# A change to a kernel

A Trainium2 kernel in raw Bass. Each change is traced through the code before it is run; then its result is given, and at the end why.

## The inputs

From the reference program:

~~~python
kernel_name = 'mk_sandwich_d2_jaxref_r8_be8f3e'
~~~

The reference program's inputs, by name, type and shape:

~~~text
L0_attn_x: float32 [4, 1024, 128]
L0_attn_Wqkv: float32 [384, 128]
L0_attn_Wout: float32 [128, 128]
L0_ffn_w_ln1: float32 [128]
L0_ffn_Wq: float32 [128, 1024]
L0_ffn_Wkva: float32 [128, 48]
L0_ffn_Wkvb: float32 [16, 512]
L0_ffn_Wo: float32 [1024, 128]
L0_ffn_w_ln2: float32 [128]
L0_ffn_Wgate: float32 [128, 8]
L0_ffn_expert_bias: float32 [8]
L0_ffn_Wg: float32 [8, 128, 64]
L0_ffn_Wu: float32 [8, 128, 64]
L0_ffn_Wd: float32 [8, 64, 128]
L0_ffn_sWg: float32 [1, 128, 64]
L0_ffn_sWu: float32 [1, 128, 64]
L0_ffn_sWd: float32 [1, 64, 128]
L1_attn_w_qkv: float32 [128, 384]
L1_ffn_U1: float32 [128, 32]
L1_ffn_V1: float32 [32, 512]
L1_ffn_b1: float32 [512]
L1_ffn_U2: float32 [512, 32]
L1_ffn_V2: float32 [32, 128]
L1_ffn_b2: float32 [128]
~~~

## The kernel

This version passes the check below. Parts that the changes do not touch are left out, as marked.

~~~python
from contextlib import ExitStack
import concourse.bass as bass
from concourse import mybir
import numpy as np
P = 128
F32 = mybir.dt.float32
BF16 = mybir.dt.bfloat16
ALU = mybir.AluOpType
ACT = mybir.ActivationFunctionType
AX_X = mybir.AxisListType.X
BATCH, T, C = 4, 1024, 128
TOK = BATCH * T
TILES = TOK // P
CH = 512
CT = CH // P
HALVES = T // CH
# ... lines 17 to 25 left out
BASE = 1
# ... lines 27 to 32 left out
RANK, DFF = 32, 512
# ... lines 34 to 66 left out
def build(nc, ins, consts, out):
    stack = ExitStack()
    with stack:
# ... lines 70 to 72 left out
        def sem(name):
            phase_sems.append(nc.alloc_semaphore(name=name))
            nc.sync.sem_inc(phase_sems[-1], BASE)
            return phase_sems[-1]
# ... lines 77 to 97 left out
        x_res = sb("x_res", [P, TILES, C])
# ... lines 99 to 103 left out
        FOLDED = ("wq_nope", "wkvb_z", "wo_nope")
        TABLES = ("cos_q", "sin_q", "cos_k", "sin_k")
        w_sb = {n: sb("w_" + n, list(a.shape)) for n, a in consts.items() if n not in FOLDED + TABLES}
        wabs = sb("wabs", [C, NQ // 2, 2, LAT, QUAD])
        wout_m = sb("wout_m", [P, 2, C])
        ps = stack.enter_context(nc.psum_tensor("ps", [P, 8, UNIT], F32))
# ... lines 110 to 125 left out
        def work(*shape, dt=F32, parts=P):
            n = int(np.prod(shape))
            words = n if dt == F32 else (n + 1) // 2
            a = area[0:parts, area_at[0]:area_at[0] + words]
            area_at[0] += words
            assert area_at[0] <= 24576
            if dt != F32:
                a = a.bitcast(dt)
            names = "abcde"[:len(shape)]
            if len(shape) > 1:
                a = a.rearrange("p (" + " ".join(names) + ") -> p " + " ".join(names),
                                **{k: v for k, v in zip(names[1:], shape[1:])})
            return a
# ... lines 139 to 145 left out
        with nc.Block() as block:
            @block.sync
            def _(sp):
                sp.dma_start(x_res[:, :, :], ins["x"].rearrange("b (t p) c -> p (b t) c", p=P)).then_inc(ld_w, 16)
                for n, w in w_sb.items():
                    sp.dma_start(w[tuple(slice(None) for _ in w.shape)], consts[n]).then_inc(ld_w, 16)
                sp.wait_ge(ld_w, 16 * (1 + len(w_sb)) + BASE)
# ... lines 153 to 166 left out
            def _(pe):
                pe.wait_ge(ld_w, 16 * (1 + len(w_sb)) + BASE)
# ... lines 169 to 191 left out
        def tiles_of(res, b, u):
            return res[:, bass.ds((b * HALVES + u) * CT, CT), :]
        class Norm:
            def __init__(self, name):
# ... lines 196 to 203 left out
                self.s_out = sem(name + "_out")
            def stats(self, dve, b, u, src):
                dve.wait_ge(self.s_ve, 2 * b + BASE)
                for t in range(CT):
                    i = nc.vector.bn_stats(self.bn[:, u, t, :], src[:, t, :])
                i.then_inc(self.s_bn, 1)
                wait_alone(dve, self.s_bn, 2 * b + u + 1)
                for t in range(CT):
                    i = nc.vector.bn_aggr(self.mv[:, u, t, :], self.bn[:, u, t, :])
                i.then_inc(self.s_mv, 1)
            def inverse(self, pool, b, u):
                wait_alone(pool, self.s_mv, 2 * b + u + 1, (self.s_out, 2 * b))
                nc.gpsimd.tensor_scalar(self.ve[:, u, :], self.mv[:, u, :, 1], EPS, None, ALU.add).then_inc(self.s_ve, 1)
                pool.wait_ge(self.s_ve, 2 * b + u + 1 + BASE)
                nc.gpsimd.tensor_tensor(self.rstd[:, u, :], self.ve[:, u, :], minus_half[:, :], ALU.pow)\
                    .then_inc(self.s_rstd, 1)
            def apply(self, dve, b, u, src, dst):
                dve.wait_ge(self.s_rstd, 2 * b + u + 1 + BASE)
                for t in range(CT):
                    i = nc.vector.tensor_scalar(dst[:, t, :], src[:, t, :], self.mv[:, u, t, 0:1],
                                                self.rstd[:, u, t:t + 1], ALU.subtract, ALU.mult)
                i.then_inc(self.s_out, 1)
        class RootMean:
            def __init__(self, name):
# ... lines 228 to 235 left out
                self.s_out = sem(name + "_out")
            def squares(self, act, b, u, src):
# ... lines 238 to 244 left out
            def inverse(self, pool, b, u):
                wait_alone(pool, self.s_ms, 2 * b + u + 1, (self.s_out, 2 * b))
                nc.gpsimd.tensor_scalar(self.ve[:, u, :], self.ms[:, u, :], EPS, None, ALU.add).then_inc(self.s_ve, 1)
                pool.wait_ge(self.s_ve, 2 * b + u + 1 + BASE)
                nc.gpsimd.tensor_tensor(self.rinv[:, u, :], self.ve[:, u, :], minus_half[:, :], ALU.pow)\
                    .then_inc(self.s_rinv, 1)
            def apply(self, act, b, u, src, dst, dst_free):
                wait_alone(act, self.s_rinv, 2 * b + u + 1, dst_free)
                for t in range(CT):
                    i = nc.scalar.activation(dst[:, t, :], src[:, t, :], ACT.Copy, scale=self.rinv[:, u, t:t + 1])
                i.then_inc(self.s_out, 1)
        def transpose_chunk(bank, src):
# ... lines 257 to 262 stand in the diff
            xn = work(2, CT, C)
            xnT = work(2, CH)
            rest = work(2, 2, CH)
            parts = work(2, 2, 3, CH, dt=BF16)
            v_pad = work(2, CT, HEADS, VW)
            s_pad = sem(name + "_pad")
            s_T = sem(name + "_T")
            s_xT = sem(name + "_xT")
# ... lines 271 to 277 left out
            s_st = [sem(name + f"_st{u}") for u in range(2)]
            with nc.Block() as block:
                @block.vector
                def _(dve):
# ... lines 282 to 284 left out
                    with dve.Fori(0, BATCH) as b:
                        for u in range(2):
                            norm.stats(dve, b, u, tiles_of(x_res, b, u))
                        for u in range(2):
                            dve.wait_ge(s_T, 2 * b + BASE)
                            norm.apply(dve, b, u, tiles_of(x_res, b, u), xn[:, u, :, :])
                        for u in range(2):
# ... lines 292 to 297 left out
                            dve.wait_ge(s_st[u], 16 * 7 * b + BASE)
# ... lines 299 to 312 left out
                def _(pe):
                    with pe.Fori(0, BATCH) as b:
                        for u in range(2):
                            pe.wait_ge(norm.s_out, 2 * b + u + 1 + BASE)
                            pe.wait_ge(s_xT, 2 * b + BASE)
                            transpose_chunk(u, xn[:, u, :, :]).then_inc(s_T, 1)
                        for u in range(2):
                            pe.wait_ge(s_xT, 2 * b + u + 1 + BASE)
# ... lines 321 to 330 left out
                def _(act):
                    with act.Fori(0, BATCH) as b:
                        for u in range(2):
                            act.wait_ge(s_T, 2 * b + u + 1 + BASE)
                            act.wait_ge(s_v, 2 * b + BASE)
                            nc.scalar.activation(xnT[:, u, :], ps[:, u, :], ACT.Copy).then_inc(s_xT, 1)
                        for u in range(2):
                            act.wait_ge(s_st[u], 16 * 7 * b + BASE)
# ... lines 339 to 347 left out
                def _(sp):
                    sp.wait_ge(s_pad, 2 + BASE)
                    with sp.Fori(0, BATCH) as b:
                        for u in range(2):
                            sp.wait_ge(s_vp, 2 * b + u + 1 + BASE)
                            sp.dma_start(
                                v8_d[bass.ds(b * T + u * CH, CH), :].rearrange("(t p) w -> p t w", p=P),
                                v_pad[:, u, :, :, :].rearrange("p t h w -> p t (h w)")).then_inc(s_st[u], 16)
                            sp.wait_ge(s_p3, 4 * b + 2 * u + 2 + BASE)
                            for s, d in enumerate((q8_d, k8_d)):
                                for part in range(3):
                                    sp.dma_start(
                                        d[bass.ds(b * NQ, NQ), :, part, :, :, u * CH:(u + 1) * CH]
                                        .rearrange("n a d h t -> n a (d h) t"),
                                        parts[:, u, s, part, :]).then_inc(s_st[u], 16)
                    for u in range(2):
                        sp.wait_ge(s_st[u], 16 * 7 * BATCH + BASE)
# ... lines 365 to 727 left out
        def finish_heads8(name, wo):
            area_at[0] = 0
            norm = Norm(name + "ln")
# ... lines 731 to 736 left out
            s_T = sem(name + "_T")
# ... lines 738 to 741 left out
            s_y = sem(name + "_y")
            s_yc = sem(name + "_yc")
            s_res = sem(name + "_res")
            s_nr = sem(name + "_nr")
            with nc.Block() as block:
                @block.sync
                def _(sp):
                    with sp.Fori(0, BATCH) as b:
                        for u in range(2):
                            sp.wait_ge(s_T, 4 * 2 * b + BASE)
# ... lines 752 to 755 left out
                def _(pe):
                    pe.sem_inc(s_rd, 0) if False else None
                    with pe.Fori(0, BATCH) as b:
                        for u in range(2):
                            pe.wait_ge(s_ld[u], 16 * (b + 1) + BASE)
                            for t in range(CT):
# ... lines 762 to 765 left out
                                i.then_inc(s_T, 1)
                        if wo is not None:
# ... lines 768 to 771 left out
                            for u in range(2):
# ... lines 773 to 777 left out
                                i.then_inc(s_y, 1)
                @block.scalar
                def _(act):
                    if wo is not None:
                        with act.Fori(0, BATCH) as b:
                            for u in range(2):
                                act.wait_ge(s_T2, 2 * b + u + 1 + BASE)
                                act.wait_ge(s_y, 2 * b + BASE)
                                nc.scalar.activation(onT[:, u, :], ps[:, 2 + u, :], ACT.Copy).then_inc(s_c2, 1)
                            for u in range(2):
                                act.wait_ge(s_y, 2 * b + u + 1 + BASE)
                                act.wait_ge(s_res, 2 * b + BASE)
                                nc.scalar.activation(y[:, u, :, :].rearrange("p a b -> p (a b)"), ps[:, 4 + u, :],
                                                     ACT.Copy).then_inc(s_yc, 1)
# ... lines 792 to 797 left out
                def _(dve):
                    dve.sem_inc(s_on, 2)
                    with dve.Fori(0, BATCH) as b:
                        for u in range(2):
                            if wo is not None:
                                dve.wait_ge(s_T2, 2 * b + BASE)
                            else:
                                dve.wait_ge(norm.s_out, 2 * b + BASE)
                            for t in range(CT):
                                dve.wait_ge(s_T, 8 * b + 4 * u + t + 1 + BASE)
# ... lines 808 to 820 left out
                        for u in range(2):
                            src = (y if wo is not None else on)[:, u, :, :]
                            norm.apply(dve, b, u, src, src)
                            dve.wait_ge(norm.s_out, 2 * b + u + 1 + BASE)
                            nc.vector.tensor_tensor(tiles_of(x_res, b, u), tiles_of(x_res, b, u), src, ALU.add)\
                                .then_inc(s_res, 1)
        def project_latent():
            name = "pl"
            area_at[0] = 0
            norm = Norm(name + "ln")
            rms = RootMean(name + "rm")
            xr = work(2, CT, C)
            xrT = work(2, CH)
            JOBS = 7
# ... lines 835 to 837 left out
            rest = work(JOBS, CH)
# ... lines 839 to 845 left out
            s_T = sem(name + "_T")
            s_xT = sem(name + "_xT")
# ... lines 848 to 857 left out
            s_st = [sem(f"{name}_st{j}") for j in range(JOBS)]
            tab = {True: ("cos_k", "sin_k"), False: ("cos_q", "sin_q")}
            def job(b, u, j):
                return b * 2 * JOBS + u * JOBS + j, (u * JOBS + j) % 2, (MD if j == 6 else P), j not in (4, 5)
            def stores(j):
                return 6 if j == JOBS - 1 else 3
# ... lines 864 to 879 stand in the diff
            with nc.Block() as block:
                @block.vector
                def _(dve):
                    nc.vector.memset(v_pad, 0.0).then_inc(s_pad, 1)
                    dve.wait_ge(s_pad, 1 + BASE)
                    nc.vector.memset(v_pad[:, :, :, LAT:LAT + 1], 1.0).then_inc(s_pad, 1)
                    dve.sem_inc(s_cs, 2)
                    dve.wait_ge(s_tab, 16 * len(TABLES) + BASE)
                    def statistics(b, u):
                        norm.stats(dve, b, u, tiles_of(x_res, b, u))
                    def apply(b, u):
                        dve.wait_ge(rms.s_out, 2 * b + BASE)
                        dve.wait_ge(s_xst[u], 16 * b + BASE)
                        norm.apply(dve, b, u, tiles_of(x_res, b, u), xx[:, u, :, :])
# ... lines 894 to 898 left out
                    def jobs(b, u, ahead):
                        dve.wait_ge(s_v, 2 * b + u + 1 + BASE)
                        dve.wait_ge(s_vst[u], 16 * b + BASE)
                        nc.vector.tensor_copy(v_pad[:, u, :, 0:LAT],
                                              ps[:, 2 + u, 0:CT * LAT].rearrange("p (t r) -> p t r", t=CT))\
                            .then_inc(s_vp, 1)
                        for j in range(JOBS):
                            n, r, rows, rot = job(b, u, j)
                            dve.wait_ge(s_mm, n + 1 + JOBS + BASE)
                            if rot:
                                dve.wait_ge(s_val, n + BASE)
                                cs, sn = tab[j == 6]
                                nc.vector.tensor_tensor(t_cos[0:rows, r, :], ps[0:rows, 4 + 2 * r, :],
                                                        table[cs][:, u * CH:(u + 1) * CH], ALU.mult)
                                nc.vector.tensor_tensor(t_sin[0:rows, r, :], ps[0:rows, 5 + 2 * r, :],
                                                        table[sn][:, u * CH:(u + 1) * CH], ALU.mult)\
                                    .then_inc(s_cs, 1)
                            else:
                                dve.wait_ge(s_r1, n + 1 + BASE)
                                nc.vector.tensor_copy(val[:, j, :], ps[:, 4 + 2 * r, :]).then_inc(s_cs, 1)
# ... lines 919 to 925 stand in the diff
                    run_chunks(dve, jobs, (statistics, apply), drain)
                @block.gpsimd
                def _(pool):
                    pool.sem_inc(rms.s_go, 1)
                    pool.sem_inc(s_val, 1)
                    pool.sem_inc(s_r1, JOBS)
                    def first_rest(b, u, j):
# ... lines 933 to 935 left out
                        nc.gpsimd.tensor_tensor(rest[0:rows, j, :], val[0:rows, j, :],
                                                parts[0:rows, j, 0, :], ALU.subtract).then_inc(s_r1, 1)
                    def jobs(b, u, ahead):
                        for j in range(JOBS):
                            n, r, rows, rot = job(b, u, j)
                            if rot:
                                wait_alone(pool, s_cs, n + 1 + 2, (s_r1, n + 1))
                                nc.gpsimd.tensor_tensor(val[0:rows, j, :], t_cos[0:rows, r, :],
                                                        t_sin[0:rows, r, :], ALU.add).then_inc(s_val, 1)
                            else:
                                pool.wait_ge(s_cs, n + 1 + 2 + BASE)
                                pool.wait_ge(s_val, n + 1 + BASE)
                                pool.sem_inc(s_val, 1)
                            old = behind(u, j, 1)
# ... lines 950 to 956 stand in the diff
                @block.tensor
                def _(pe):
                    pe.sem_inc(s_mm, JOBS)
                    def turn(b, u):
                        pe.wait_ge(rms.s_out, 2 * b + u + 1 + BASE)
                        pe.wait_ge(s_xT, 2 * b + BASE)
                        transpose_chunk(u, xr[:, u, :, :]).then_inc(s_T, 1)
                    def jobs(b, u, ahead):
                        pe.wait_ge(s_xT, 2 * b + u + 1 + BASE)
                        pe.wait_ge(s_vp, 2 * b + BASE)
                        for t in range(CT):
                            i = nc.tensor.matmul(ps[:, 2 + u, t * LAT:(t + 1) * LAT],
                                                 xrT[:, u, t * P:(t + 1) * P], w_sb["wkva"][:, 0:LAT],
                                                 start=True, stop=True)
                        i.then_inc(s_v, 1)
                        for j in range(JOBS):
                            n, r, rows, rot = job(b, u, j)
                            pe.wait_ge(s_cs, n + 1 + BASE)
                            if j < 4:
                                wa, wb = w_sb["wq_rope"][:, j, :], w_sb["wq_rope_sw"][:, j, :]
                            elif j < 6:
                                wa = wabs[:, j - 4, :, :, :].rearrange("p a b c -> p (a b c)")
                            else:
                                wa, wb = w_sb["wkva"][:, :], w_sb["wkva_sw"][:, :]
                            i = nc.tensor.matmul(ps[0:rows, 4 + 2 * r, :], wa, xrT[:, u, :], start=True, stop=True)
                            if rot:
                                i = nc.tensor.matmul(ps[0:rows, 5 + 2 * r, :], wb, xrT[:, u, :],
# ... lines 984 to 990 stand in the diff
                        act.wait_ge(norm.s_out, 2 * b + u + 1 + BASE)
                        rms.squares(act, b, u, xx[:, u, :, :])
                    def apply(b, u):
                        rms.apply(act, b, u, xx[:, u, :, :], xr[:, u, :, :], (s_T, 2 * b))
                    def copy_turned(b, u):
                        act.wait_ge(s_T, 2 * b + u + 1 + BASE)
                        act.wait_ge(s_mm, JOBS * (2 * b + u) + BASE)
                        nc.scalar.activation(xrT[:, u, :], ps[:, u, :], ACT.Copy, scale=w_sb["ln1"][:, 0:1])\
                            .then_inc(s_xT, 1)
                    def second_part(b, u, j):
                        n, r, rows, rot = job(b, u, j)
                        act.wait_ge(s_r1, n + 1 + JOBS + BASE)
                        nc.scalar.activation(parts[0:rows, j, 1, :], rest[0:rows, j, :], ACT.Copy)\
                            .then_inc(s_p2, 1)
                    def jobs(b, u, ahead):
                        for j in range(JOBS):
                            n, r, rows, rot = job(b, u, j)
                            act.wait_ge(s_val, n + 2 + BASE)
                            act.wait_ge(s_st[j], 16 * stores(j) * (2 * b + u) + BASE)
                            nc.scalar.activation(parts[0:rows, j, 0, :], val[0:rows, j, :], ACT.Copy)\
                                .then_inc(s_p1, 1)
# ... lines 1012 to 1018 stand in the diff
                    sp.wait_ge(s_pad, 2 + BASE)
                    sp.sem_inc(s_p3, JOBS)
                    for n in TABLES:
                        sp.dma_start(table[n], consts[n]).then_inc(s_tab, 16)
                    def store_xx(b, u):
                        sp.wait_ge(norm.s_out, 2 * b + u + 1 + BASE)
                        sp.dma_start(xx_d[bass.ds(b * T + u * CH, CH), :].rearrange("(t p) c -> p t c", p=P),
                                     xx[:, u, :, :]).then_inc(s_xst[u], 16)
                    def jobs(b, u, ahead):
                        sp.wait_ge(s_vp, 2 * b + u + 1 + BASE)
                        sp.dma_start(vm_d[bass.ds(b * T + u * CH, CH), :].rearrange("(t p) w -> p t w", p=P),
                                     v_pad[:, u, :, :]).then_inc(s_vst[u], 16)
                        tok = slice(u * CH, (u + 1) * CH)
                        for j in range(JOBS):
                            n, r, rows, rot = job(b, u, j)
                            wait_alone(sp, s_p3, n + 1 + JOBS)
                            if j < 4:
                                for part in range(3):
                                    sp.dma_start(qm_d[bass.ds(b * NQ + j, 1), part, LAT:MD, :, tok]
                                                 .rearrange("n r h t -> (n r h) t"),
                                                 parts[:, j, part, :]).then_inc(s_st[j], 16)
                            elif j < 6:
                                for part in range(3):
                                    sp.dma_start(qm_d[bass.ds(b * NQ + 2 * (j - 4), 2), part, 0:LAT, :, tok]
                                                 .rearrange("n r h t -> n (r h) t"),
                                                 parts[:, j, part, :]).then_inc(s_st[j], 16)
                            else:
                                for t in range(6):
                                    sp.dma_start(kterm_d[t // 2][bass.ds(b, 1), (t % 2) * MD:(t % 2 + 1) * MD, tok]
# ... lines 1048 to 1054 stand in the diff
                    for j in range(JOBS):
                        sp.wait_ge(s_st[j], 16 * stores(j) * 2 * BATCH + BASE)
        x2_res = v_buf[:, :, :].rearrange("p a b -> p (a b)").rearrange("p (t c) -> p t c", c=C)
        def finish_latent():
            name = "fl"
            area_at[0] = 0
            oT = work(2, NQ, CH)
            rden = work(2, CT, HEADS)
            on = work(2, CT, 2 * P)
            onT = work(2, 2, CH)
# ... lines 1065 to 1067 left out
            s_T = sem(name + "_T")
# ... lines 1069 to 1072 left out
            s_y = sem(name + "_y")
            s_x2 = sem(name + "_x2")
            with nc.Block() as block:
                @block.sync
                def _(sp):
                    with sp.Fori(0, BATCH) as b:
                        for u in range(2):
                            sp.wait_ge(s_T, 8 * b + BASE)
# ... lines 1081 to 1088 left out
                def _(pe):
                    with pe.Fori(0, BATCH) as b:
                        for u in range(2):
                            pe.wait_ge(s_ld[u], 16 * (b + 1) + BASE)
                            for t in range(CT):
# ... lines 1094 to 1097 left out
                                i.then_inc(s_T, 1)
# ... lines 1099 to 1106 left out
                        for u in range(2):
# ... lines 1108 to 1114 left out
                            i.then_inc(s_y, 1)
                @block.scalar
                def _(act):
                    with act.Fori(0, BATCH) as b:
                        for u in range(2):
                            for half in range(2):
                                act.wait_ge(s_T2, 4 * b + 2 * u + half + 1 + BASE)
                                act.wait_ge(s_y, 2 * b + BASE)
# ... lines 1123 to 1125 left out
                def _(dve):
                    dve.sem_inc(s_on, 2)
                    with dve.Fori(0, BATCH) as b:
                        for u in range(2):
                            dve.wait_ge(s_T2, 4 * b + BASE)
                            for t in range(CT):
                                dve.wait_ge(s_T, 8 * b + 4 * u + t + 1 + BASE)
# ... lines 1133 to 1139 left out
                        for u in range(2):
                            dve.wait_ge(s_y, 2 * b + u + 1 + BASE)
                            dve.wait_ge(s_xx[u], 16 * (b + 1) + BASE)
                            nc.vector.tensor_tensor(
                                tiles_of(x2_res, b, u), ps[:, 6 + u, :].rearrange("p (t c) -> p t c", c=C),
                                xx[:, u, :, :], ALU.add).then_inc(s_x2, 1)
        def experts():
            name = "me"
            area_at[0] = 0
            norm = Norm(name + "ln")
            rms = RootMean(name + "rm")
            GP = PAIRS + 1
# ... lines 1152 to 1161 left out
            hT = work(2, GP, CH)
            ffn = work(2, CT, C)
            s_T = sem(name + "_T")
            s_xT = sem(name + "_xT")
# ... lines 1166 to 1174 left out
            s_h = sem(name + "_h")
# ... lines 1176 to 1178 left out
            s_res = sem(name + "_res")
            GATE = 12
            with nc.Block() as block:
# ... lines 1182 to 1217 left out
                def _(pe):
                    with pe.Fori(0, BATCH) as b:
# ... lines 1220 to 1238 left out
                        for u in range(2):
                            pe.wait_ge(s_cc, 2 * b + u + 1 + BASE)
                            for j in range(GP):
# ... lines 1242 to 1244 left out
                                pe.wait_ge(s_h, n + 1 + BASE)
# ... lines 1246 to 1253 left out
                        for u in range(2):
                            pe.wait_ge(s_hc, PAIRS * (2 * b + u + 1) + BASE)
                            pe.wait_ge(s_h, GP * (2 * b + u + 1) + 2 + BASE)
# ... lines 1257 to 1264 left out
                def _(dve):
                    dve.sem_inc(s_h, 2)
                    def gate(b, u):
                        c = [GATE * (2 * b + u)]
                        def step(i):
                            i.then_inc(s_g, 1)
                            c[0] = c[0] + 1
                            dve.wait_ge(s_g, c[0] + BASE)
# ... lines 1273 to 1300 left out
                        nc.vector.tensor_reduce(red[:, u, :], comb[:, u, :, :], AX_X, ALU.add).then_inc(s_gs, 1)
# ... lines 1302 to 1307 left out
                    with dve.Fori(0, BATCH) as b:
# ... lines 1309 to 1311 left out
                        for u in range(2):
                            dve.wait_ge(s_z, 2 * b + BASE)
                            for j in range(GP):
# ... lines 1315 to 1318 left out
                                nc.vector.tensor_tensor(hT[0:rows, u, j, :], ps[0:rows, 4 + r, :],
                                                        silu[0:rows, r, :], ALU.mult).then_inc(s_h, 1)
                                if j < PAIRS:
                                    dve.wait_ge(s_h, n + 1 + 2 + BASE)
# ... lines 1323 to 1325 left out
                        for u in range(2):
                            dve.wait_ge(s_z, 2 * b + u + 1 + BASE)
                            dve.wait_ge(s_res, 2 * b + BASE)
                            nc.vector.tensor_tensor(ffn[:, u, :, :],
                                                    ps[:, 6 + u, :].rearrange("p (t c) -> p t c", c=C),
                                                    tiles_of(x2_res, b, u), ALU.add).then_inc(s_ff, 1)
                            dve.wait_ge(s_ff, 2 * b + u + 1 + BASE)
                            norm.stats(dve, b, u, ffn[:, u, :, :])
                        for u in range(2):
                            norm.apply(dve, b, u, ffn[:, u, :, :], ffn[:, u, :, :])
                            dve.wait_ge(norm.s_out, 2 * b + u + 1 + BASE)
                            nc.vector.tensor_tensor(tiles_of(x_res, b, u), tiles_of(x_res, b, u), ffn[:, u, :, :],
                                                    ALU.add).then_inc(s_res, 1)
        def low_rank_ffn():
            name = "lf"
            area_at[0] = 0
# ... lines 1342 to 1361 stand in the diff
            s_st = [sem(f"{name}_st{u}") for u in range(2)]
# ... lines 1363 to 1460 stand in the diff
        project_heads8("p0", w_sb["wq0"][:, :], w_sb["wk0"][:, :], w_sb["wv0"][:, :])
        end_phase()
        attention("a0", 8.0 ** -0.5, latent=False, has_max=False, clip=True)
        end_phase()
        finish_heads8("f0", w_sb["wout0"][:, :])
# ... lines 1466 to 1482 left out
def lay_out(inputs):
# ... lines 1484 to 1486 left out
    w0, w1 = a["L0_attn_Wqkv"].T, a["L1_attn_w_qkv"]
# ... lines 1488 to 1500 left out
    wkvb = a["L0_ffn_Wkvb"].reshape(LAT, HEADS, 32)
    z = np.zeros((32, HEADS, P), f)
    for h in range(HEADS):
        z[:, h, (h % 8) * LAT:(h % 8 + 1) * LAT] = wkvb[:, h].T
    c["wkvb_z"] = z
    c["wo_nope"] = a["L0_ffn_Wo"].reshape(HEADS, 64, C)[:, 0:32].transpose(1, 0, 2)
    c["ln1"] = a["L0_ffn_w_ln1"].reshape(C, 1)
    c["ln2"] = a["L0_ffn_w_ln2"].reshape(C, 1)
    c["wgate"] = a["L0_ffn_Wgate"]
    c["bias"] = np.broadcast_to(a["L0_ffn_expert_bias"], (P, EXPERTS))
    c["wg"] = np.concatenate([a["L0_ffn_Wg"], a["L0_ffn_sWg"]]).transpose(1, 0, 2).reshape(C, -1)
    c["wu"] = np.concatenate([a["L0_ffn_Wu"], a["L0_ffn_sWu"]]).transpose(1, 0, 2).reshape(C, -1)
# ... lines 1513 to 1520 stand in the diff
    cos, sin = np.repeat(np.cos(ang), 2, 0), np.repeat(np.sin(ang), 2, 0)
    sin[0::2] = -sin[0::2]
    c["cos_q"], c["sin_q"] = np.repeat(cos, QUAD, 0), np.repeat(sin, QUAD, 0)
    c["cos_k"] = np.concatenate([np.ones((LAT, T), f), cos])
    c["sin_k"] = np.concatenate([np.zeros((LAT, T), f), sin])
    e = np.arange(EXPERTS)
    c["earlier"] = np.broadcast_to((e[None, :] < e[:, None]).astype(f).reshape(-1), (P, EXPERTS * EXPERTS))
    c["spread"] = np.repeat(np.eye(EXPERTS, dtype=f), INNER, axis=1)
    return {k: np.ascontiguousarray(v) for k, v in c.items()}
def kernel(**inputs):
# ... lines 1531 to 1536 left out
    for n, v in lay_out(inputs).items():
        arrays["in_" + n] = v
        consts[n] = nc.dram_tensor("in_" + n, v.shape, F32, kind="ExternalInput").ap()
# ... lines 1540 to 1542 left out
~~~

## The check

Each version is built for the chip and then run in the instruction-level simulator with its race detector on. The run must end, and the outputs must be finite and agree with the reference within bounds. A version can fail by a data race, a semaphore race, a deadlock, NaN or inf, wrong values, a read of memory that it has not written, or a refusal by the build. The simulator fills memory that was never written with NaN and refuses most reads of bytes that still belong to an earlier tile.

## Change 1, to the kernel above

~~~diff
--- before.py
+++ after.py
@@ -257,6 +257,18 @@
             for t in range(CT):
                 i = nc.tensor.transpose(ps[:, bank, t * P:(t + 1) * P], src[:, t, :], identity[:, :])
             return i
+        def run_chunks(eng, body, front=(), rest=None):
+            for step in front:
+                step(0, 0)
+            with eng.Fori(0, BATCH - 1) as b:
+                body(b, 0, (b, 1))
+                body(b, 1, (b + 1, 0))
+                if rest is not None:
+                    rest(b)
+            body(BATCH - 1, 0, (BATCH - 1, 1))
+            body(BATCH - 1, 1, None)
+            if rest is not None:
+                rest(BATCH - 1)
         def project_heads8(name, wq, wk, wv):
             area_at[0] = 0
             norm = Norm(name + "ln")
@@ -864,16 +876,6 @@
             def behind(u, j, d):
                 at = u * JOBS + j - d
                 return divmod(at, JOBS) if 0 <= at < 2 * JOBS else None
-            def run_chunks(eng, jobs, front, rest):
-                for step in front:
-                    step(0, 0)
-                with eng.Fori(0, BATCH - 1) as b:
-                    jobs(b, 0, (b, 1))
-                    jobs(b, 1, (b + 1, 0))
-                    rest(b)
-                jobs(BATCH - 1, 0, (BATCH - 1, 1))
-                jobs(BATCH - 1, 1, None)
-                rest(BATCH - 1)
             def step_ahead(j, ahead, at):
                 if ahead is not None and j in at:
                     at[j](*ahead)
@@ -919,7 +921,7 @@
                             old = behind(u, j, 3)
                             if old is not None:
                                 third_part(b, *old)
-                            step_ahead(j, ahead, {0: statistics, 2: apply})
+                            step_ahead(j, ahead, {0: statistics, 1: apply})
                     def drain(b):
                         for d in (3, 2, 1):
                             third_part(b, 1, JOBS - d)
@@ -950,7 +952,7 @@
                             if old is not None:
                                 first_rest(b, *old)
                             step_ahead(j, ahead, {0: lambda b, u: norm.inverse(pool, b, u),
-                                                  3: lambda b, u: rms.inverse(pool, b, u)})
+                                                  2: lambda b, u: rms.inverse(pool, b, u)})
                     run_chunks(pool, jobs, (lambda b, u: norm.inverse(pool, b, u),
                                             lambda b, u: rms.inverse(pool, b, u)),
                                lambda b: first_rest(b, 1, JOBS - 1))
@@ -984,7 +986,7 @@
                                                      start=True, stop=True)
                             i.then_inc(s_mm, 1)
                             step_ahead(j, ahead, {5: turn})
-                    run_chunks(pe, jobs, (turn,), lambda b: None)
+                    run_chunks(pe, jobs, (turn,))
                 @block.scalar
                 def _(act):
                     def squares(b, u):
@@ -1012,7 +1014,7 @@
                             old = behind(u, j, 1)
                             if old is not None:
                                 second_part(b, *old)
-                            step_ahead(j, ahead, {2: squares, 4: apply, 5: copy_turned})
+                            step_ahead(j, ahead, {1: squares, 3: apply, 5: copy_turned})
                     run_chunks(act, jobs, (squares, apply, copy_turned), lambda b: second_part(b, 1, JOBS - 1))
                 @block.sync
                 def _(sp):
@@ -1048,7 +1050,7 @@
                                                  .rearrange("n r t -> (n r) t"),
                                                  parts[0:MD, j, KTERM[t], :]).then_inc(s_st[j], 16)
                             step_ahead(j, ahead, {0: store_xx})
-                    run_chunks(sp, jobs, (store_xx,), lambda b: None)
+                    run_chunks(sp, jobs, (store_xx,))
                     for u in range(2):
                         sp.wait_ge(s_vst[u], 16 * BATCH + BASE)
                         sp.wait_ge(s_xst[u], 16 * BATCH + BASE)
@@ -1342,20 +1344,19 @@
             norm = Norm(name + "a")
             norm2 = Norm(name + "b")
             FB = DFF // P
+            w1 = work(DFF)
+            w2 = work(FB, C)
             xn = work(2, CT, C)
             xnT = work(2, CH)
-            pT = work(2, CH)
             hT = work(2, FB, CH)
-            qT = work(2, CH)
             y = work(2, CT, C)
+            h_bank0, y_bank0 = 2, 6
+            s_fold = sem(name + "_fold")
+            s_w = sem(name + "_w")
             s_T = sem(name + "_T")
             s_xT = sem(name + "_xT")
-            s_p = sem(name + "_p")
-            s_pc = sem(name + "_pc")
             s_h = sem(name + "_h")
             s_gl = sem(name + "_gl")
-            s_q = sem(name + "_q")
-            s_qc = sem(name + "_qc")
             s_y = sem(name + "_y")
             s_yb = sem(name + "_yb")
             s_res = sem(name + "_res")
@@ -1363,98 +1364,93 @@
             with nc.Block() as block:
                 @block.vector
                 def _(dve):
-                    with dve.Fori(0, BATCH) as b:
-                        for u in range(2):
-                            norm.stats(dve, b, u, tiles_of(x_res, b, u))
-                        for u in range(2):
-                            dve.wait_ge(s_T, 2 * b + BASE)
-                            norm.apply(dve, b, u, tiles_of(x_res, b, u), xn[:, u, :, :])
-                        for u in range(2):
-                            dve.wait_ge(s_p, 2 * b + u + 1 + BASE)
-                            dve.wait_ge(s_h, 2 * FB * b + BASE)
-                            nc.vector.tensor_copy(pT[0:RANK, u, :], ps[0:RANK, 2, :]).then_inc(s_pc, 1)
-                        for u in range(2):
-                            dve.wait_ge(s_q, 2 * b + u + 1 + BASE)
-                            dve.wait_ge(s_y, 2 * b + BASE)
-                            nc.vector.tensor_copy(qT[0:RANK, u, :], ps[0:RANK, 5, :]).then_inc(s_qc, 1)
-                        for u in range(2):
-                            dve.wait_ge(s_y, 2 * b + u + 1 + BASE)
-                            dve.wait_ge(s_res, 2 * b + BASE)
-                            nc.vector.tensor_tensor(y[:, u, :, :],
-                                                    ps[:, 6 + u, :].rearrange("p (t c) -> p t c", c=C),
-                                                    w_sb["b2"][:, :].unsqueeze(1).to_broadcast([P, CT, C]), ALU.add)\
-                                .then_inc(s_yb, 1)
-                            dve.wait_ge(s_yb, 2 * b + u + 1 + BASE)
-                            norm2.stats(dve, b, u, y[:, u, :, :])
-                        for u in range(2):
-                            norm2.apply(dve, b, u, y[:, u, :, :], y[:, u, :, :])
-                            dve.wait_ge(norm2.s_out, 2 * b + u + 1 + BASE)
-                            nc.vector.tensor_tensor(tiles_of(x_res, b, u), tiles_of(x_res, b, u), y[:, u, :, :],
-                                                    ALU.add).then_inc(s_res, 1)
+                    dve.sem_inc(s_yb, 1)
+                    dve.wait_ge(s_fold, 1 + BASE)
+                    nc.vector.tensor_copy(w1, ps[:, h_bank0, :])
+                    nc.vector.tensor_copy(w2.rearrange("p f c -> p (f c)"), ps[:, h_bank0 + 1, :]).then_inc(s_w, 1)
+                    def front(b, u):
+                        norm.stats(dve, b, u, tiles_of(x_res, b, u))
+                        dve.wait_ge(s_T, 2 * b + BASE)
+                        norm.apply(dve, b, u, tiles_of(x_res, b, u), xn[:, u, :, :])
+                    def body(b, u, ahead):
+                        if not isinstance(b, int):
+                            front(b + 1, u)
+                        dve.wait_ge(s_y, 2 * b + u + 2 + BASE)
+                        dve.wait_ge(s_res, 2 * b + BASE)
+                        nc.vector.tensor_tensor(y[:, u, :, :],
+                                                ps[:, y_bank0 + u, :].rearrange("p (t c) -> p t c", c=C),
+                                                w_sb["b2"][:, :].unsqueeze(1).to_broadcast([P, CT, C]), ALU.add)\
+                            .then_inc(s_yb, 1)
+                        dve.wait_ge(s_yb, 2 * b + u + 2 + BASE)
+                        norm2.stats(dve, b, u, y[:, u, :, :])
+                        norm2.apply(dve, b, u, y[:, u, :, :], y[:, u, :, :])
+                        dve.wait_ge(norm2.s_out, 2 * b + u + 1 + BASE)
+                        nc.vector.tensor_tensor(tiles_of(x_res, b, u), tiles_of(x_res, b, u), y[:, u, :, :],
+                                                ALU.add).then_inc(s_res, 1)
+                    run_chunks(dve, body, (front, lambda b, u: front(0, 1)))
                 @block.gpsimd
                 def _(pool):
-                    with pool.Fori(0, BATCH) as b:
-                        for u in range(2):
-                            norm.inverse(pool, b, u)
-                        for u in range(2):
-                            norm2.inverse(pool, b, u)
+                    def body(b, u, ahead):
+                        if not isinstance(b, int):
+                            norm.inverse(pool, b + 1, u)
+                        norm2.inverse(pool, b, u)
+                    run_chunks(pool, body, (lambda b, u: norm.inverse(pool, 0, 0),
+                                            lambda b, u: norm.inverse(pool, 0, 1)))
                 @block.tensor
                 def _(pe):
-                    with pe.Fori(0, BATCH) as b:
-                        for u in range(2):
-                            pe.wait_ge(norm.s_out, 2 * b + u + 1 + BASE)
-                            pe.wait_ge(s_xT, 2 * b + BASE)
-                            transpose_chunk(u, xn[:, u, :, :]).then_inc(s_T, 1)
-                        for u in range(2):
-                            pe.wait_ge(s_xT, 2 * b + u + 1 + BASE)
-                            pe.wait_ge(s_pc, 2 * b + u + BASE)
-                            nc.tensor.matmul(ps[0:RANK, 2, :], w_sb["u1"][:, :], xnT[:, u, :], start=True, stop=True)\
-                                .then_inc(s_p, 1)
-                        for u in range(2):
-                            pe.wait_ge(s_pc, 2 * b + u + 1 + BASE)
+                    pe.sem_inc(s_h, FB)
+                    pe.sem_inc(s_y, 1)
+                    nc.tensor.matmul(ps[:, h_bank0, :], w_sb["u1t"][:, :], w_sb["v1"][:, :], start=True, stop=True)
+                    for f in range(FB):
+                        i = nc.tensor.matmul(ps[:, h_bank0 + 1, f * C:(f + 1) * C], w_sb["u2t"][:, f * P:(f + 1) * P],
+                                             w_sb["v2"][:, :], start=True, stop=True)
+                    i.then_inc(s_fold, 1)
+                    def turn(b, u):
+                        pe.wait_ge(norm.s_out, 2 * b + u + 1 + BASE)
+                        pe.wait_ge(s_xT, 2 * b + BASE)
+                        transpose_chunk(u, xn[:, u, :, :]).then_inc(s_T, 1)
+                    def body(b, u, ahead):
+                        pe.wait_ge(s_xT, 2 * b + u + 1 + BASE)
+                        for f in range(FB):
+                            pe.wait_ge(s_gl, FB * (2 * b + u) + f + 1 + BASE)
+                            nc.tensor.matmul(ps[:, h_bank0 + f, :], w1[:, f * P:(f + 1) * P], xnT[:, u, :],
+                                             start=True, stop=True).then_inc(s_h, 1)
+                        if ahead is not None:
+                            turn(*ahead)
+                        pe.wait_ge(s_yb, 2 * b + u + BASE)
+                        pe.wait_ge(s_gl, FB * (2 * b + u + 2) + BASE)
+                        for t in range(CT):
                             for f in range(FB):
-                                n = 2 * FB * b + FB * u + f
-                                pe.wait_ge(s_gl, n + 1 + BASE)
-                                nc.tensor.matmul(ps[:, 3 + f % 2, :], w_sb["v1"][:, f * P:(f + 1) * P],
-                                                 pT[0:RANK, u, :], start=True, stop=True).then_inc(s_h, 1)
-                        for u in range(2):
-                            pe.wait_ge(s_qc, 2 * b + u + BASE)
-                            pe.wait_ge(s_gl, FB * (2 * b + u + 1) + 2 + BASE)
-                            for f in range(FB):
-                                i = nc.tensor.matmul(ps[0:RANK, 5, :], w_sb["u2"][:, f, :], hT[:, u, f, :],
+                                i = nc.tensor.matmul(ps[:, y_bank0 + u, t * P:(t + 1) * P],
+                                                     hT[:, u, f, t * P:(t + 1) * P], w2[:, f, :],
                                                      start=(f == 0), stop=(f == FB - 1))
-                            i.then_inc(s_q, 1)
-                        for u in range(2):
-                            pe.wait_ge(s_qc, 2 * b + u + 1 + BASE)
-                            pe.wait_ge(s_yb, 2 * b + BASE)
-                            for t in range(CT):
-                                i = nc.tensor.matmul(ps[:, 6 + u, t * P:(t + 1) * P],
-                                                     qT[0:RANK, u, t * P:(t + 1) * P], w_sb["v2"][:, :],
-                                                     start=True, stop=True)
-                            i.then_inc(s_y, 1)
+                        i.then_inc(s_y, 1)
+                    pe.wait_ge(s_w, 1 + BASE)
+                    run_chunks(pe, body, (turn,))
                 @block.scalar
                 def _(act):
-                    act.sem_inc(s_gl, 2)
-                    with act.Fori(0, BATCH) as b:
-                        for u in range(2):
-                            act.wait_ge(s_T, 2 * b + u + 1 + BASE)
-                            act.wait_ge(s_p, 2 * b + BASE)
-                            nc.scalar.activation(xnT[:, u, :], ps[:, u, :], ACT.Copy).then_inc(s_xT, 1)
-                        for u in range(2):
-                            act.wait_ge(s_q, 2 * b + BASE)
-                            for f in range(FB):
-                                n = 2 * FB * b + FB * u + f
-                                act.wait_ge(s_h, n + 1 + BASE)
-                                nc.scalar.activation(hT[:, u, f, :], ps[:, 3 + f % 2, :], ACT.Gelu_apprx_tanh,
-                                                     bias=w_sb["b1"][:, f:f + 1]).then_inc(s_gl, 1)
+                    act.sem_inc(s_gl, FB)
+                    def copy_turned(b, u):
+                        act.wait_ge(s_T, 2 * b + u + 1 + BASE)
+                        act.wait_ge(s_h, FB * (2 * b + u) + BASE)
+                        nc.scalar.activation(xnT[:, u, :], ps[:, u, :], ACT.Copy).then_inc(s_xT, 1)
+                    def body(b, u, ahead):
+                        act.wait_ge(s_y, 2 * b + u + BASE)
+                        for f in range(FB):
+                            act.wait_ge(s_h, FB * (2 * b + u + 1) + f + 1 + BASE)
+                            nc.scalar.activation(hT[:, u, f, :], ps[:, h_bank0 + f, :], ACT.Gelu_apprx_tanh,
+                                                 bias=w_sb["b1"][:, f:f + 1]).then_inc(s_gl, 1)
+                        if ahead is not None:
+                            copy_turned(*ahead)
+                    run_chunks(act, body, (copy_turned,))
                 @block.sync
                 def _(sp):
-                    with sp.Fori(0, BATCH) as b:
-                        for u in range(2):
-                            sp.wait_ge(s_res, 2 * b + u + 1 + BASE)
-                            sp.dma_start(out.rearrange("b (t p) c -> p (b t) c", p=P)
-                                         [:, bass.ds((b * HALVES + u) * CT, CT), :],
-                                         tiles_of(x_res, b, u)).then_inc(s_st[u], 16)
+                    def body(b, u, ahead):
+                        sp.wait_ge(s_res, 2 * b + u + 1 + BASE)
+                        sp.dma_start(out.rearrange("b (t p) c -> p (b t) c", p=P)
+                                     [:, bass.ds((b * HALVES + u) * CT, CT), :],
+                                     tiles_of(x_res, b, u)).then_inc(s_st[u], 16)
+                    run_chunks(sp, body)
                     for u in range(2):
                         sp.wait_ge(s_st[u], 16 * BATCH + BASE)
         end_phase()
@@ -1513,8 +1509,7 @@
     wd = np.concatenate([a["L0_ffn_Wd"], a["L0_ffn_sWd"]]).reshape(-1, C)
     wd = np.concatenate([wd, np.zeros((INNER, C), f)])
     c["wd"] = wd.reshape(PAIRS + 1, P, C).transpose(1, 0, 2)
-    c["u1"], c["v1"], c["v2"] = a["L1_ffn_U1"], a["L1_ffn_V1"], a["L1_ffn_V2"]
-    c["u2"] = a["L1_ffn_U2"].reshape(DFF // P, P, RANK).transpose(1, 0, 2)
+    c["u1t"], c["v1"], c["u2t"], c["v2"] = a["L1_ffn_U1"].T, a["L1_ffn_V1"], a["L1_ffn_U2"].T, a["L1_ffn_V2"]
     c["b1"] = a["L1_ffn_b1"].reshape(DFF // P, P).T
     c["b2"] = np.broadcast_to(a["L1_ffn_b2"], (P, C))
     ang = np.outer(np.arange(T, dtype=f), f(1.0) / f(100000.0) ** (np.arange(0, 32, 2, dtype=f) / f(32))).T
~~~

### Trace

1. The hunks, in order.
- Helper: `run_chunks` moves to the outer scope and gains defaults for `front` and `rest`.
- project_latent DVE: `apply` of the next chunk moves from j=2 to j=1 (xx, norm.s_out).
- project_latent Pool: `rms.inverse` moves from j=3 to j=2.
- project_latent PE and SP: the empty `rest` is dropped.
- project_latent ACT: squares moves 2→1, apply 4→3, and copy_turned stays at 5.
- low_rank_ffn allocations: pT and qT go, w1 (512 words) and w2 (512 words) come. Semaphores s_p, s_pc, s_q, s_qc go, s_fold and s_w come. Banks are 0-1 turned, 2-5 h, 6-7 y.
- low_rank_ffn bodies: all five engines are rewritten.
- lay_out: u1 and u2 become u1t and u2t, both with 32 partitions.

2. Helper. Both outer-scope uses come after its definition. Loop trips are b=0..2, then the integer b=3 twice. With `rest=None` nothing is called, which equals the old empty lambda. Chunks are 0..7 in order, c=2b+u.

3. Latent DVE. Can `apply` at j=1 starve? It waits `rms.s_out` ≥ 2b', `s_xst[u]` ≥ 16b' and `s_rstd` ≥ c'+1.
- For chunk c=0 the next is (0,1), needing rms.s_out ≥ 0 and s_rstd ≥ 2. Pool produces the latter at the end of its j=0, from s_mv set at the end of DVE j=0.
- For c=1 the next is (1,0), needing rms.s_out ≥ 2. Chunk 1 must already be normalised for PE to run chunk 1 jobs, so that holds.
- xx[u'] was last read for chunk c-1 by squares, the rms apply and the store. The rms.s_out and s_xst waits cover all three at any j.

4. Latent ring. Is there a cycle after the shift?
- ACT j=1 squares needs norm.s_out from the end of DVE j=1. For u=1, DVE j=1 first runs `third_part(b,0,5)`, whose body is left out. ACT's second part of job 5 was issued at j=6 of the previous chunk, before it stands at squares.
- Pool j=1 needs s_cs and ACT's first part of job 0, both earlier. Pool j=2 first needs job 2's products and ACT's first part of job 1, issued before squares. It then takes s_ms from squares.
- ACT j=2 needs `first_rest` of job 1, issued in pool j=2 before the inverse. ACT j=3 needs s_val of job 3 and `first_rest` of job 2, both issued after the pool inverse, and then s_rinv. PE turn at j=5 needs rms.s_out from ACT j=3.
- No arrow points back. The order squares, inverse, apply keeps its spacing. Part of `squares` is left out, but on the visible pattern its unseen waits can concern only earlier chunks or Pool's start credit on `rms.s_go`.

5. Fold shapes. U1.T is [32,128] as stationary and V1 is [32,512] as moving, so bank 2 gets U1·V1, [128,512], a full bank. For each f, u2t[:, f*128:+128] is [32,128] with v2 [32,128], so bank 3 columns f*128 get U2 block f times V2. The four 128-column groups are each single matmuls with start. The Trainium skill's PSUM page says start clears bits and not data, so finished groups survive. lay_out supplies both names, and w_sb is built from consts. The unused names leave along with their reads.

6. Fold ordering. PE increments s_fold on the last matmul, and matmuls complete in program order. DVE waits s_fold 1, copies bank 2 then bank 3 to w1 and w2, and increments s_w on the second copy. ScalarE and VectorE queues are strict FIFO by the same page, so the first copy is covered. PE waits s_w 1 before any use of w1 or reuse of banks 2 and 3. Those bytes are written before being read.

7. Space. Area: 512+512+1024+1024+4096+1024 = 8192 words plus two small norms, under 24576. Weights grow from 32+128 to 128+512 words, which is 1920 bytes per partition. The full sum cannot be formed.

8. PE h matmuls against Gelu. s_gl starts at 4.
- Chunk c, block f waits 4c+f+1. Chunk 0 waits 1..4, met by the start value. Chunk 1 f=0 waits 5, met by Gelu(0,0). Chunk 7 f=3 waits 32, which is 28 real, the last Gelu of chunk 6. Bank 2+f is therefore free.
- ACT waits s_h ≥ 4(c+1)+f+1 with start 4, which is 4c+f+1 real, exactly this matmul.

9. Turned chunks.
- copy_turned(c) waits s_h ≥ 4c, that is 4(c-1) real, so chunk c-2 has finished reading xnT[u]. It also waits s_T ≥ c+1.
- turn waits s_xT ≥ 2b. At u=1 chunk 2b-1 has left bank 1, and at u=0 bank 0 is free a chunk sooner than needed. PE already passed s_xT ≥ 2b+2 before turn(b+1,0), so it does not stall.

10. hT and y banks.
- ACT waits s_y ≥ c with start 1, so c-1 real: chunk c-2 has finished reading hT[u].
- The PE y phase waits s_gl ≥ 4(c+2), that is 4(c+1) real, all Gelus of c. It waits s_yb ≥ c with start 1, that is c-1 adds, so chunk c-2 has left bank 6+u. Chunk 2 needs one add, chunk 0's: exact.
- DVE waits s_y ≥ c+2, which is c+1 real: this chunk. DVE reads one of banks 6 and 7 while PE may write only the other.
- Accumulation runs f=0..3 inside each t, so no two groups in the bank are open together.

11. DVE front two chunks ahead. Does it block what it waits for?
- Body (0,0) runs front(1,0): s_ve ≥ 2 from the two prologue inverses, then s_T ≥ 2 from turn(0,1) in PE body 0. That needs norm.s_out 2 from the prologue.
- Body (1,0) runs front(2,0) with s_T ≥ 4, from turn(1,1) in PE body 2. PE reaches it after y of chunk 1, needing s_yb ≥ 1. Then norm.s_out 4 comes from front(1,1), already run.
- Body (2,0) needs s_T ≥ 6; PE needs s_yb ≥ 3 before it, and DVE has made 1+4. The final b=3 is an int, so front is skipped.

12. Pool order. inverse(0,0), inverse(0,1), then norm(b+1,u) and norm2(b,u): the same order as DVE makes the statistics. norm.inverse(1,0) waits s_out 2, given by the prologue. No cycle.

13. Is mv[:,0] overwritten by front(1,0) while apply(0,0) reads it? No direct s_out wait stands there. bn_aggr follows the wait on s_bn from bn_stats, itself queued behind apply(0,0) on a FIFO engine, so apply has completed. Pool's read of mv is covered by s_ve ≥ 2. rstd is covered by s_out ≥ 2(b+1), and xn[u] by s_T.

14. y and x_res. The y write waits s_res ≥ 2b, covering chunk c-2's last read. norm2.stats follows s_yb c+2 (c+1 real), and the residual add follows norm2.s_out c+1. The store waits s_res c+1, and front reads only later tiles. Final store count is 16*4 per u.

15. Start credits. s_h, s_y, s_gl and s_yb are each raised only by their own engine after the base. Their first real increment comes behind s_fold or s_w or a later wait, so the credit precedes it.

16. Algebra. (xU1)V1+b1, Gelu, (hU2)V2+b2 is the same product reassociated in fp32, so only rounding changes.

17. Weighing. No fault is found. The riskiest access is the y matmul into bank 6+u under the looser `s_yb` ≥ 2b+u, closed by the credit of 1 and the two banks. Remaining doubt lies in omitted lines (wait_alone, squares, total SBUF). The forecast is a pass.

Verdict before the run: it passes the check (chance of passing: 86 in 100).

### Result

The version failed with a semaphore race.

~~~text
SemaphoreRace: Activation (I-25540) waits for semaphore $114 lf_h >= 6, which can be met by SP (I-24986) (incremented it to 5), PE (I-25357) (incremented it to 6) and also by SP (I-24986) (incremented it to 5), PE (I-25357) (incremented it to 6), PE (I-25361) (incremented it to 7), PE (I-25365) (incremented it to 8), PE (I-25369) (incremented it to 9): on hardware the wait may pass after either.
~~~

## Trying a fix

The Activation wait for `lf_h` >= 6 is chunk 0's first Gelu: FB + 1 + BASE. It counts PE's credit of 4, SP's base increment (to 5) and PE's f=0 matmul (to 6); 7, 8 and 9 are f=1 to f=3. PE's `s_gl` waits for f=0, 1, 2 are >= 2, 3, 4, all met by the new credit `act.sem_inc(s_gl, FB)` without SP's base. So f=1 and f=2 are ordered after neither the wait nor SP's `s_h` base: without that base, credit, f=0 and f=1 also make 6. Step 15 overlooked the base. One cure is therefore that PE follow the bases. `s_res` is allocated after `s_h`, `s_gl`, `s_y` and `s_yb`, so one wait on its base, before PE's credits, covers all four.

~~~diff
--- before.py
+++ after.py
@@ -1399,4 +1399,5 @@
                 @block.tensor
                 def _(pe):
+                    pe.wait_ge(s_res, BASE)
                     pe.sem_inc(s_h, FB)
                     pe.sem_inc(s_y, 1)
~~~

SP increments the bases in allocation order, so each PE credit and matmul now follows the `s_h` base. Increments 7 to 9 follow both SP's increment and f=0 in PE order. DVE raises `s_res` only after PE's y matmuls, so the new wait has no race or cycle, and no space is added. `s_gl`, `s_y` and `s_yb` recount safely through PE. A second fault hidden later in the phase is the main risk. Chance of passing: 85 in 100.

The patched version passed the check.

The run confirms that PE's wait on the `s_res` base closes the race; the patched version was not run on a chip. It cures the race with real order, keeps the whole change, and gives up only PE's freedom to start the fold before SP's bases. "Step 15 overlooked the base" is inexact: the step names the base and assumes that credits follow it. ACT's and DVE's credits were left unordered against SP's bases, and the check accepts that.

## Why change 1 failed

An increment that a wait did not count and that could meet it in place of one counted is safe only when it is ordered after the wait or after the increments counted; `sem` puts one of those on SP. Before the change `act.wait_ge(s_q, 2 * b + BASE)` stood ahead of the Gelu waits: `s_q` had no credit and was created after `s_h`, so at the start only SP could meet it. On PE's side the first h matmul waited through `s_pc` for DVE's copy to `pT`, which stood behind `dve.wait_ge(s_h, 2 * FB * b + BASE)`; at b=0 only SP's base could meet that, so every h matmul followed the `s_h` base.

By the code's arithmetic only the checker objects: either way of reaching the count includes the first matmul, and a late base only delays.

The trace in hindsight. Step 15 went wrong: it said that the semaphores are each "raised only by their own engine after the base". Nothing ordered PE's credit or its first three h matmuls behind SP's base; `sem` puts the base on `nc.sync`, another engine. Step 8 had already taken "s_gl starts at 4" and "start 4" for `s_h` as settled values. Its "exactly this matmul" was therefore false for the first Gelu, whose count f=0 and f=1 could also reach without the base.

Two printed facts would have shown it. The list of `sem(...)` lines puts `s_fold` and `s_w` ahead of `s_h`, so the `s_w` wait in step 6 does not cover its base. Step 10 read ACT's `s_y` wait only as c-1 real; at chunk 0 base or credit alone meets it. Step 1 listed s_pc and s_q among the removed semaphores, but no step asked what the waits on them had ordered. The buffer counts of steps 8 and 10 hold as lower bounds, and the patched version keeps them unchanged.

To carry over. When a semaphore gets a start value from one engine and increments from another, check for each wait that every increment it does not count, and that could meet it in place of one that it counts, is ordered after the wait or after all that it counts, the start value included. One way to get that order is an earlier wait, on the path of the engine that raises the semaphore, that cannot pass without a start value given no earlier than this one by the same engine. Recheck this when a rewrite deletes semaphores or reorders their creation.
